# A change to a kernel

A Trainium2 kernel in Tile for eight cores. Each change is traced through the code before it is run; then its result is given, and at the end why.

## The inputs

From the reference program:

~~~python
kernel_name = 'mk_adj_ffn_d1_adj_r2_bdda69'
~~~

The reference program's inputs, by name, type and shape, before any split over the cores:

~~~text
x: bfloat16 [8192, 128]
adj: bfloat16 [8192, 8192]
L0_gnn_gcn_w: bfloat16 [128, 128]
L0_gnn_gcn_b: bfloat16 [128]
L0_gnn_ln_g: bfloat16 [128]
L0_gnn_ln_b: bfloat16 [128]
L0_gnn_w_in: bfloat16 [128, 512]
L0_gnn_conv_w: bfloat16 [256, 4]
L0_gnn_conv_b: bfloat16 [256]
L0_gnn_w_xp: bfloat16 [256, 40]
L0_gnn_w_dt: bfloat16 [8, 256]
L0_gnn_b_dt: bfloat16 [256]
L0_gnn_A_log: bfloat16 [256, 16]
L0_gnn_D_skip: bfloat16 [256]
L0_gnn_w_out: bfloat16 [256, 128]
L0_ffn_W_ih: bfloat16 [512, 128]
L0_ffn_W_hh: bfloat16 [512, 128]
L0_ffn_b_ih: bfloat16 [512]
L0_ffn_b_hh: bfloat16 [512]
L0_ffn_W_lin: bfloat16 [2, 128]
L0_ffn_b_lin: bfloat16 [2]
L0_ffn_fw_att: bfloat16 [1, 128]
L0_ffn_bw_att: bfloat16 [1, 128]
~~~

## The kernel

This version passes the check below.

~~~python
import numpy as np
import concourse.bass as bass
from concourse import masks, mybir
A = mybir.ActivationFunctionType
O = mybir.AluOpType
BF = mybir.dt.bfloat16
F32 = mybir.dt.float32
U32 = mybir.dt.uint32
G8 = [list(range(8))]
P = 128
NSEG = 4
NITER = 6
ADJ_BUFS = 3
ON_PE = [False] * 8 + [True] * 8
GATES = (0, 3, 1, 2)
EXP_LN = "natural_log_exp_and_others"
def input_shard_spec():
    return {}
class Stage:
    def __init__(self, work, after=(), done=None, lat=0.2, take=None, free=None, need=None, at=0.0):
        self.work, self.after, self.done, self.lat = work, after, done, lat
        self.take, self.free, self.need, self.at = take, free, need, at
class Planner:
    def __init__(self, start):
        self.free_at = {e: start for e in ("PE", "ACT", "DVE", "POOL", "SP", "DMA")}
        self.times = {}
        self.locked = {}
        self.streams = []
    def add(self, gen, prio, at=0.0):
        st = next(gen, None)
        if st is not None:
            self.streams.append([gen, prio, at, st])
    def start(self, e):
        gen, prio, at, st = e
        if any(k not in self.times for k in st.after):
            return None
        if (st.take and st.take in self.locked) or (st.need and st.need in self.locked):
            return None
        r = max([at, st.at] + [self.times[k] for k in st.after])
        return max(r, self.free_at[st.work[0][0]]), r
    def run(self):
        while self.streams:
            best = None
            for e in self.streams:
                t = self.start(e)
                if t is not None and (best is None or (t[0], e[1]) < best[0]):
                    best = ((t[0], e[1]), e, t[1])
            assert best is not None, [(e[1], e[3].after, e[3].take, e[3].need) for e in self.streams]
            _, e, r = best
            st = e[3]
            for eng, dur in st.work:
                b = max(self.free_at[eng], r)
                r = self.free_at[eng] = b + dur
                r += 0.2
            r += st.lat - 0.2
            e[2] = r
            if st.done:
                self.times[st.done] = r
            if st.take:
                self.locked[st.take] = True
            nxt = next(e[0], None)
            if st.free:
                self.locked.pop(st.free)
            if nxt is None:
                self.streams.remove(e)
            else:
                e[3] = nxt
class Kernel:
    def __init__(self, tc, ins, outs):
        self.tc, self.nc, self.ins, self.out = tc, tc.nc, ins, outs[0]
    def load_x(self, wp):
        nc = self.nc
        self.xl = wp.tile([P, 2, 2, 2, P], BF, name="xl")
        xv = self.ins["x"].rearrange("(h p r f) d -> p r h (f d)", h=2, p=P, r=8)
        for h in range(2):
            (nc.sync, nc.scalar)[h].dma_start(
                out=self.xl[:, h].rearrange("p b e d -> p (b e d)"),
                in_=xv[:, bass.ds(self.pid, 1), h].rearrange("p o f -> p (o f)"),
            )
        self.xo = wp.tile([P, NSEG, 2, P], BF, name="xo")
        self.ident = wp.tile([P, P], BF, name="ident")
        masks.make_identity(nc, self.ident[:])
        self.eps = wp.tile([P, 1], F32, name="eps")
        nc.gpsimd.memset(self.eps[:], 1e-5)
        nc.scalar.preload_act_table_set(EXP_LN)
        self.rows_in = wp.tile([16, P], BF, name="rows_in")
        nc.gpsimd.memset(self.rows_in[:], 0.0)
        self.ones_row = wp.tile([1, 512], BF, name="ones_row")
    def fetch(self, q, name, shape, src, dtype=BF):
        t = self.wp.tile(shape, dtype, name=name)
        q.dma_start(out=t[:] if len(src.shape) == len(shape) else t[:].rearrange("p a b -> p (a b)"), in_=src)
        return t
    def load_consts_early(self):
        nc, ins, get = self.nc, self.ins, self.fetch
        g = lambda k: ins["L0_gnn_" + k]
        f = lambda k: ins["L0_ffn_" + k]
        row = lambda ap: ap.unsqueeze(0)
        ac, po = nc.scalar, nc.gpsimd
        R = self.rows_in
        self.gcn_w = get(ac, "gcn_w", [P, P], g("gcn_w")[:, :])
        self.gcn_b = get(ac, "gcn_b", [1, P], row(g("gcn_b")[:]))
        ac.dma_start(out=R[0:1], in_=row(g("ln_g")[:]))
        ac.dma_start(out=R[1:2], in_=row(g("ln_b")[:]))
        ac.dma_start(out=R[2:4], in_=g("D_skip").rearrange("(m p) -> m p", p=P))
        ac.dma_start(out=R[4:5], in_=f("fw_att")[:, :])
        ac.dma_start(out=R[5:6], in_=f("bw_att")[:, :])
        ac.dma_start(out=R[6:8], in_=f("W_lin")[:, :])
        flat = g("A_log").rearrange("c n -> (c n)")
        for m in range(2):
            ac.dma_start(
                out=R[8 + 2 * m : 10 + 2 * m],
                in_=flat[bass.ds(self.pid * 256 + m * 2048, 256)].rearrange("(h l) -> h l", h=2),
            )
        self.w_in = get(po, "w_in", [P, 512], g("w_in")[:, :])
        self.cw = get(po, "cw", [1, 1024], row(g("conv_w")[:, :].rearrange("c k -> (c k)")))
        self.w_xp = get(po, "w_xp", [P, 2, 40], g("w_xp").rearrange("(m p) k -> p m k", p=P))
        self.w_dt = get(po, "w_dt", [8, 256], g("w_dt")[:, :])
        self.conv_row = get(po, "conv_row", [1, 256], row(g("conv_b")[:]))
        self.dt_row = get(po, "dt_row", [1, 256], row(g("b_dt")[:]))
    def load_consts_late(self):
        nc, ins, get = self.nc, self.ins, self.fetch
        g = lambda k: ins["L0_gnn_" + k]
        po = nc.gpsimd
        po.memset(self.ones_row[:], 1.0)
        oh = np.zeros((32, 4, 8, 16), np.float32)
        for t in range(4):
            for c in range(8):
                oh[8 * t + c, t, c, :] = 1.0
        tab = nc.inline_tensor(oh.reshape(32, 512), name="oh_tab")
        self.oh = get(po, "oh", [32, 4, P], tab[:, :])
        tab = nc.inline_tensor(
            np.ascontiguousarray(oh.reshape(32, 4, 128).transpose(2, 1, 0)).reshape(128, 128), name="ohT_tab"
        )
        self.ohT = get(po, "ohT", [P, 4, 32], tab[:, :])
        self.w_out = get(po, "w_out", [P, 2, P], g("w_out").rearrange("(m p) d -> p m d", p=P))
    def load_consts_last(self):
        nc, ins, get = self.nc, self.ins, self.fetch
        f = lambda k: ins["L0_ffn_" + k]
        row = lambda ap: ap.unsqueeze(0)
        po = nc.gpsimd
        xv = ins["x"].rearrange("(s r j p) d -> s p r j d", s=NSEG, r=8, j=2)
        for s in range(NSEG):
            yield Stage([("POOL", 0.7), ("DMA", 0.4)])
            po.dma_start(
                out=self.xo[:, s],
                in_=xv[s][:, bass.ds(self.gpid, 1)].rearrange("p r j d -> p (r j) d"),
            )
        yield Stage([("POOL", 0.7), ("DMA", 0.8)])
        self.wih = get(po, "wih", [P, 4, P], f("W_ih").rearrange("(g p) d -> p g d", p=P))
        yield Stage([("POOL", 0.7), ("DMA", 0.8)])
        self.whh = get(po, "whh", [P, 4, P], f("W_hh").rearrange("(g p) d -> p g d", p=P))
        yield Stage([("POOL", 1.0)])
        self.lb2 = self.wp.tile([2, 512], BF, name="lb2")
        po.dma_start(out=self.lb2[0:1], in_=row(f("b_ih")[:]))
        po.dma_start(out=self.lb2[1:2], in_=row(f("b_hh")[:]))
        yield Stage([("POOL", 1.0)], lat=3.0, done="last")
        self.blin = get(po, "blin", [P, 2], row(f("b_lin")[:]).to_broadcast([P, 2]))
        n = np.arange(32)
        before = (n[None, None, :] < (np.arange(4)[None, :] * 8 + np.arange(8)[:, None])[:, :, None]).astype(np.float32)
        tab = nc.inline_tensor(before.reshape(8, 128), name="before_tab")
        self.before = get(po, "before", [P, 4, 32], tab[bass.ds(self.gpid, 1), :].to_broadcast([P, P]), F32)
    def prep_vectors(self, wp, pp):
        nc = self.nc
        ps = pp.tile([P, 8, P], BF, name="tp")
        nc.tensor.transpose(ps[:, 0, 0:16], self.rows_in[:], self.ident[0:16, 0:16])
        self.vec = wp.tile([P, 16], F32, name="vec")
        nc.scalar.activation(self.vec[:], ps[:, 0, 0:16], A.Copy)
        place = dict(ln_g=(0, 1), ln_b=(1, 1), D=(2, 2), fw=(4, 1), bw=(5, 1), W0=(6, 1), W1=(7, 1), alog=(8, 4))
        self.v = {k: self.vec[:, a : a + w] for k, (a, w) in place.items()}
    def prep_weights(self, wp, pp):
        nc = self.nc
        w_xp = self.w_xp
        self.wk = wp.tile([P, 4, 256], BF, name="wk")
        for h in range(2):
            cs = pp.tile([P, 512], F32, name="rep")
            nc.tensor.matmul(
                cs[:], self.ones_row[:, 0:P], self.cw[:, h * 512 : h * 512 + 512], start=True, stop=True
            )
            nc.vector.tensor_mul(
                self.wk[:, :, h * P : h * P + P],
                self.w_in[:, h * P : h * P + P].unsqueeze(1).to_broadcast([P, 4, P]),
                cs[:].rearrange("p (c k) -> p k c", k=4),
            )
        ps = pp.tile([P, 8, P], BF, name="tp")
        for m in range(2):
            nc.tensor.transpose(ps[0:8, m], w_xp[:, m, 0:8], self.ident[:])
        xpT = wp.tile([8, 2, P], BF, name="xpT")
        nc.vector.tensor_copy(xpT[:], ps[0:8, 0:2])
        self.wc = wp.tile([P, 2, 256], BF, name="wc")
        pw = pp.tile([P, 512], F32, name="misc", bufs=1)
        for m in range(2):
            nc.tensor.matmul(pw[:, m * 256 : m * 256 + 256], xpT[:, m], self.w_dt[:], start=True, stop=True)
        nc.vector.tensor_copy(self.wc[:].rearrange("p m c -> p (m c)"), pw[:])
        self.Aneg = wp.tile([P, 4], F32, name="Aneg")
        nc.scalar.activation(self.Aneg[:], self.v["alog"], A.Exp)
        nc.vector.tensor_scalar(self.Aneg[:], self.Aneg[:], -1.0, None, O.mult)
    def prep_lstm(self, wp, pp):
        nc = self.nc
        self.wihT = wp.tile([P, 4, P], BF, name="wihT")
        self.whhT = wp.tile([P, 4, P], BF, name="whhT")
        for key, dst in (("wih", self.wihT), ("whh", self.whhT)):
            yield Stage([("PE", 0.25), ("ACT", 0.5)], after=["last"])
            src = getattr(self, key)
            ps = pp.tile([P, 8, P], BF, name="tp")
            for k in range(4):
                nc.tensor.transpose(ps[:, k], src[:, GATES[k]], self.ident[:])
            nc.scalar.activation(dst[:], ps[:, 0:4], A.Copy)
        yield Stage([("POOL", 1.0)])
        e = nc.gpsimd
        self.ones2 = wp.tile([2, 512], BF, name="ones2")
        e.memset(self.ones2[:], 1.0)
        self.thr = wp.tile([P, 1], F32, name="thr")
        e.tensor_sub(self.thr[:], self.blin[:, 0:1], self.blin[:, 1:2])
        self.fmb = wp.tile([P, 1], F32, name="fmb")
        e.tensor_sub(self.fmb[:], self.v["fw"], self.v["bw"])
        nfw = wp.tile([P, 1], F32, name="nfw")
        e.tensor_scalar(nfw[:], self.v["fw"], -1.0, None, O.mult)
        self.diag = {}
        for key, sc in (("2", 2.0), ("nfw", nfw[:]), ("fmb", self.fmb[:])):
            yield Stage([("POOL", 0.65)])
            t = wp.tile([P, P], BF, name="diag" + key)
            e.tensor_scalar(t[:], self.ident[:], sc, None, O.mult)
            self.diag[key] = t
        yield Stage([("POOL", 0.9)])
        self.W1c = wp.tile([P, P], BF, name="W1c")
        e.tensor_copy(self.W1c[:], self.v["W1"].to_broadcast([P, P]))
        self.W0c = wp.tile([P, P], BF, name="W0c")
        e.tensor_scalar(self.W0c[:], self.v["W0"].to_broadcast([P, P]), -1.0, None, O.mult)
    def rstd(self, out, var):
        nc = self.nc
        nc.scalar.activation(out, var, A.Ln, bias=self.eps[:])
        nc.scalar.activation(out, out, A.Exp, scale=-0.5)
    def norm_x(self, sp, dst):
        nc, tc = self.nc, self.tc
        xl = self.xl[:].rearrange("p h b e d -> p (h b e) d")
        dv = dst[:].rearrange("p h (r b) e d -> p h r (b e d)", r=8)
        mine = sp.tile([P, 8, P], BF, name="xn_mine", bufs=1)
        mv = sp.tile([P, 8, 2], F32, name="mv", bufs=1)
        rs = sp.tile([P, 8], F32, name="rs8", bufs=1)
        with tc.collective(replica_groups=G8, shared_outs=[dst[:]], sems=1) as cc:
            (r,) = cc.sems
            n = 0
            for h in range(2):
                sl = slice(4 * h, 4 * h + 4)
                for i in range(4 * h, 4 * h + 4):
                    st = sp.tile([P, 6], F32, name="st", bufs=4)
                    nc.vector.bn_stats(st[:], xl[:, i])
                    nc.vector.bn_aggr(mv[:, i], st[:])
                self.rstd(rs[:, sl], mv[:, sl, 1])
            for h in range(2):
                sl = slice(4 * h, 4 * h + 4)
                for i in range(4 * h, 4 * h + 4):
                    (nc.gpsimd if i % 4 == 3 else nc.vector).tensor_scalar(
                        mine[:, i], xl[:, i], mv[:, i, 0:1], rs[:, i : i + 1], O.subtract, O.mult
                    )
                n += cc.remote_dma_broadcast_einops(
                    dv[:, h], mine[:, sl].rearrange("p i d -> p (i d)"), remote_sem=r, repeat="R p f -> S p R f"
                )
            cc.wait_inc(r, n, acquire=[dst[:]])
    def load_adj(self, n):
        nc = self.nc
        s, j, h = n // 4, n // 2 % 2, n % 2
        cols = slice(h * 4096, h * 4096 + 4096)
        raw = self.pools["adj"].tile([P, 4096], BF, name="raw")
        if ON_PE[n]:
            av = self.ins["adj"].rearrange("(s r j p) k -> s j r p k", s=NSEG, r=8, j=2)
            nc.sync.dma_start(
                out=raw[:], in_=av[s][j][bass.ds(self.pid, 1), :, cols].rearrange("r p k -> (r p) k")
            )
        else:
            av = self.ins["adj"].rearrange("(s r j g p) k -> s j r p g k", s=NSEG, r=8, j=2, g=4)
            for a in range(4):
                lo = h * 4096 + a * 1024
                nc.sync.dma_start(
                    out=raw[32 * a : 32 * a + 32].rearrange("p (g k) -> p g k", g=4),
                    in_=av[s][j][bass.ds(self.pid, 1), :, :, lo : lo + 1024].rearrange("r p g k -> (r p) g k"),
                )
        self.raws[n] = raw
    def adj_loads(self):
        for n in range(ADJ_BUFS, 16):
            yield Stage(
                [("SP", 0.4 if ON_PE[n] else 1.6), ("DMA", 3.18)], after=["flip%d" % (n - ADJ_BUFS)],
                done="raw%d" % n, lat=2.2,
            )
            self.load_adj(n)
    def adj_flips(self):
        nc = self.nc
        unit = 0
        for n in range(16):
            after = ["raw%d" % n] + (["used%d" % (n - 3)] if n >= 3 else [])
            if ON_PE[n]:
                for i in range(4):
                    if unit >= 2:
                        after.append("unit%d" % (unit - 2))
                    on_dve = self.plan.free_at["DVE"] + 1.0 < self.plan.free_at["ACT"]
                    yield Stage(
                        [("PE", 0.5), ("DVE", 0.65) if on_dve else ("ACT", 0.95)], after=after, done="unit%d" % unit
                    )
                    if i == 0:
                        raw = self.raws.pop(n)
                        aT = self.aTs[n] = self.pools["adjT"].tile([P, 4096], BF, name="aT")
                        rv = raw[:].rearrange("p (k b e) -> p b e k", b=16, e=2)
                    ps = self.pools["psum"].tile([P, 8, P], BF, name="tp")
                    for k in range(8):
                        nc.tensor.transpose(ps[:, k], rv[:, i * 4 + k // 2, k % 2], self.ident[:])
                    dst, src = aT[:, i * 1024 : i * 1024 + 1024], ps[:].rearrange("p k r -> p (k r)")
                    if on_dve:
                        nc.vector.tensor_copy(dst, src)
                    else:
                        nc.scalar.activation(dst, src, A.Copy)
                    self.plan.times["aT%d.%d" % (n, i)] = self.plan.times["unit%d" % unit]
                    unit += 1
            else:
                for i in range(2):
                    yield Stage([("DVE", 1.2)], after=after, done="half%d.%d" % (n, i))
                    if i == 0:
                        raw = self.raws.pop(n)
                        aT = self.aTs[n] = self.pools["adjT"].tile([P, 4096], BF, name="aT")
                    sl = slice(i * 2048, i * 2048 + 2048)
                    nc.vector.transpose(
                        out=aT[:, sl].bitcast(U32).rearrange("p (q r) -> p q r", r=32),
                        in_=raw[:, sl].bitcast(U32).rearrange("p (g c b) -> p g b c", g=2, c=32),
                    )
                for i in range(4):
                    self.plan.times["aT%d.%d" % (n, i)] = self.plan.times["half%d.1" % n]
            self.plan.times["flip%d" % n] = self.plan.times["aT%d.3" % n]
    def adj_products(self):
        nc = self.nc
        for n in range(16):
            blk, h = n // 2, n % 2
            for i in range(4):
                last = h == 1 and i == 3
                yield Stage(
                    [("PE", 0.55)] + ([("ACT", 0.25)] if last else []), after=["aT%d.%d" % (n, i), "xn"],
                    done="agg%d" % blk if last else "used%d" % n if i == 3 else None,
                )
                aT = self.aTs[n]
                if h + i == 0:
                    agg = self.pools["psum"].tile([P, P], F32, name="agg", bufs=1)
                for k in range(8):
                    b, e = i * 4 + k // 2, k % 2
                    if ON_PE[n]:
                        moving = aT[:, (2 * b + e) * P : (2 * b + e) * P + P]
                    else:
                        moving = aT[:].rearrange("p (g b r e) -> p b e g r", g=4, b=16, r=32)[:, b, e]
                    nc.tensor.matmul(
                        agg[:], self.xn[:, h, b, e], moving, start=h + i + k == 0, stop=last and k == 7
                    )
                if last:
                    aggT = self.pools["work"].tile([P, P], BF, name="aggT", bufs=4)
                    nc.scalar.activation(aggT[:], agg[:], A.Copy)
                    self.plan.times["used%d" % n] = self.plan.times["agg%d" % blk]
                    self.plan.add(self.rows(blk, aggT), 3)
    def rows(self, b, aggT):
        nc = self.nc
        sp, pp = self.pools["work"], self.pools["psum"]
        s, j = b // 2, b % 2
        if j == 0:
            self.hT[s] = self.pools["seg"].tile([P, 4 + 256], BF, name="hT")
        hT = self.hT[s]
        yield Stage([("PE", 0.15), ("ACT", 0.25)], after=["agg%d" % b], need="misc")
        hp = pp.tile([P, 512], F32, name="misc", bufs=1)
        nc.tensor.matmul(hp[:, 0:P], aggT[:], self.gcn_w[:], start=True, stop=False)
        nc.tensor.matmul(hp[:, 0:P], self.ones_row[:, 0:P], self.gcn_b[:], start=False, stop=True)
        hr = sp.tile([P, P], F32, name="hr", bufs=3)
        nc.scalar.activation(hr[:], hp[:, 0:P], A.Relu)
        yield Stage([("DVE", 0.5)])
        st = sp.tile([P, 6], F32, name="st", bufs=4)
        mv = sp.tile([P, 2], F32, name="mv1", bufs=3)
        nc.vector.bn_stats(st[:], hr[:])
        nc.vector.bn_aggr(mv[:], st[:])
        yield Stage([("ACT", 0.45)])
        rs = sp.tile([P, 1], F32, name="rs1", bufs=3)
        self.rstd(rs[:], mv[:, 1:2])
        yield Stage([("DVE", 0.3)])
        hn = sp.tile([P, P], BF, name="hn", bufs=3)
        nc.vector.tensor_scalar(hn[:], hr[:], mv[:, 0:1], rs[:], O.subtract, O.mult)
        yield Stage([("PE", 0.1), ("ACT", 0.4)], done="hT%d" % b)
        ps = pp.tile([P, 8, P], BF, name="tp")
        nc.tensor.transpose(ps[:, 0], hn[:], self.ident[:])
        nc.scalar.activation(
            hT[:, 4 + j * P : 4 + j * P + P], ps[:, 0], A.Identity, bias=self.v["ln_b"], scale=self.v["ln_g"]
        )
        if j == 1:
            self.plan.add(self.front(s), 2)
    def front(self, s):
        nc, tc = self.nc, self.tc
        sp, pp, seg = self.pools["work"], self.pools["psum"], self.pools["seg"]
        yield Stage(
            [("POOL", 1.0)], after=["hT%d" % (2 * s), "hT%d" % (2 * s + 1)], lat=1.8, take="front"
        )
        hT = self.hT.pop(s)
        edge = seg.tile([P, 9, 4], BF, name="edge")
        if s == 0:
            nc.vector.memset(edge[:, 0], 0.0)
        else:
            nc.gpsimd.tensor_copy(edge[:, 0], self.last_edge[:, 8])
        with tc.collective(replica_groups=G8, shared_outs=[edge[:, 1:9]], sems=1) as cc:
            (r,) = cc.sems
            n = cc.remote_dma_broadcast_einops(
                edge[:, 1:9], hT[:, 256:260], remote_sem=r, repeat="R p c -> S p R c"
            )
            cc.wait_inc(r, n, acquire=[edge[:, 1:9]])
        yield Stage([("POOL", 0.2)])
        nc.gpsimd.tensor_copy(hT[:, 0:4], edge[:, bass.ds(self.gpid, 1)].rearrange("p o c -> p (o c)"))
        self.last_edge = edge
        yield Stage([("PE", 1.5), ("ACT", 3.6)])
        sz = seg.tile([P, 2, 256], BF, name="sz")
        u = sp.tile([P, 2, 256], BF, name="u")
        flat = lambda t: t[:].rearrange("p m t -> p (m t)")
        zp = pp.tile([P, 512], F32, name="fr")
        for m in range(2):
            nc.tensor.matmul(
                zp[:, m * 256 : m * 256 + 256],
                self.w_in[:, 256 + m * P : 256 + m * P + P],
                hT[:, 4:260],
                start=True,
                stop=True,
            )
        xc = pp.tile([P, 512], F32, name="fr")
        for m in range(2):
            o = xc[:, m * 256 : m * 256 + 256]
            for k in range(4):
                nc.tensor.matmul(o, self.wk[:, k, m * P : m * P + P], hT[:, 1 + k : 257 + k], start=k == 0, stop=False)
            nc.tensor.matmul(o, self.conv_row[:, m * P : m * P + P], self.ones_row[:, 0:256], start=False, stop=True)
        nc.scalar.activation(flat(sz), zp[:], A.Silu)
        nc.scalar.activation(flat(u), xc[:], A.Silu)
        nc.scalar.preload_act_table_set(EXP_LN)
        yield Stage([("PE", 0.9), ("DVE", 0.65), ("ACT", 0.3)])
        dp = pp.tile([P, 512], F32, name="fr")
        for m in range(2):
            o = dp[:, m * 256 : m * 256 + 256]
            for k in range(2):
                nc.tensor.matmul(o, self.wc[:, k, m * P : m * P + P], u[:, k], start=k == 0, stop=False)
            nc.tensor.matmul(o, self.dt_row[:, m * P : m * P + P], self.ones_row[:, 0:256], start=False, stop=True)
        bc = pp.tile([P, 512], F32, name="fr")
        for k in range(2):
            nc.tensor.matmul(bc[0:32, 0:256], self.w_xp[:, k, 8:40], u[:, k], start=k == 0, stop=k == 1)
        sf = sp.tile([P, 512], F32, name="sf", bufs=1)
        nc.vector.tensor_scalar(sf[:], dp[:], 30.0, None, O.min)
        bcs = sp.tile([32, 256], BF, name="bcs")
        nc.scalar.activation(bcs[:], bc[0:32, 0:256], A.Copy)
        yield Stage([("ACT", 1.1)])
        nc.scalar.activation(sf[:], sf[:], A.Exp)
        nc.scalar.activation(sf[:], sf[:], A.Ln, bias=1.0)
        yield Stage([("DVE", 1.2)])
        dd = sp.tile([P, 2, 2, 256], BF, name="dd")
        half = lambda t: t[:].rearrange("p (m t) -> p m t", m=2)
        nc.vector.tensor_tensor(dd[:, :, 0], half(sf), half(dp), O.max)
        nc.vector.tensor_mul(dd[:, :, 1], dd[:, :, 0], u[:])
        yield Stage([("POOL", 1.2), ("DMA", 1.1)], lat=2.2, done="sent%d" % s, free="front")
        uds = seg.tile([P, 2, 256], BF, name="uds")
        rx = self.pools["dram"].tile([32, 2, 8, 256], BF, name="rx")
        bca = self.pools["dram"].tile([32, 8, 256], BF, name="bca")
        with tc.collective(replica_groups=G8, shared_outs=[rx[:], bca[:]], sems=1) as cc:
            (sem,) = cc.sems
            n = 0
            for m in range(2):
                n += cc.remote_dma_broadcast_einops(
                    rx[m * 16 : m * 16 + 16], dd[:, m], remote_sem=sem, rearrange="R (S q) v t -> S q v R t"
                )
            n += cc.remote_dma_broadcast_einops(bca[:], bcs[:], remote_sem=sem, repeat="R p t -> S p R t")
            cc.wait_inc(sem, n, acquire=[rx[:], bca[:]])
        self.ready[s] = (rx, bca, sz, uds)
        self.plan.add(self.scan_loads(s), 1)
        yield Stage([("DVE", 0.8)], done="uds%d" % s)
        for m in range(2):
            nc.vector.scalar_tensor_tensor(
                uds[:, m], u[:, m], self.v["D"][:, m : m + 1], sz[:, m], O.mult, O.mult
            )
    def scan_loads(self, s):
        nc = self.nc
        rx, bca, _, _ = self.ready[s]
        sp = self.pools["scan"]
        T = 2048
        old = ["scan%d.1" % (4 * s - 5)] if s >= 2 else []
        yield Stage([("SP", 0.4), ("DMA", 0.4)], after=["sent%d" % s] + old, done="dt%d" % s, lat=2.2)
        dt = sp.tile([32, T], BF, name="dt")
        nc.sync.dma_start(out=dt[:], in_=rx[:, 0].rearrange("c r t -> c (r t)"))
        rep = {}
        self.reps[s] = (dt, rep)
        self.plan.add(self.dtu_loads(s), 1)
        for key, lo in (("B", 0), ("C", 16)):
            yield Stage([("SP", 0.6), ("DMA", 1.6)], after=["sent%d" % s] + old, done="%s%d" % (key, s), lat=2.2)
            rep[key] = sp.tile([P, T], BF, name=key + "rep")
            nc.sync.dma_start(
                out=rep[key][:],
                in_=bca[lo : lo + 16].rearrange("n r t -> n (r t)").unsqueeze(0).to_broadcast([8, 16, T]),
            )
    def dtu_loads(self, s):
        rx = self.ready[s][0]
        for t in range(4):
            i = 4 * s + t
            after = ["sent%d" % s] + (["scan%d.1" % (i - 2)] if i >= 2 else [])
            yield Stage([("SP", 0.6), ("DMA", 1.6)], after=after, done="dtu%d" % i, lat=2.2)
            dtu = self.pools["scan"].tile([P, 2048], BF, name="dtu")
            self.nc.sync.dma_start(
                out=dtu[:],
                in_=rx[8 * t : 8 * t + 8, 1].rearrange("c r t -> c (r t)").unsqueeze(1).to_broadcast([8, 16, 2048]),
            )
            self.dtus[i] = dtu
    def decays(self):
        nc = self.nc
        for i in range(4 * NSEG):
            s, t = i // 4, i % 4
            for half in range(2):
                after = ["dt%d" % s] + (["scan%d.1" % (i - 2)] if i >= 2 else [])
                yield Stage([("PE", 0.45), ("ACT", 1.15)], after=after, done="dA%d.%d" % (i, half))
                dt = self.reps[s][0]
                if half == 0:
                    dA = self.dAs[i] = self.pools["scan"].tile([P, 2048], F32, name="dA")
                for c in range(2 * half, 2 * half + 2):
                    ps = self.pools["psum"].tile([P, 512], F32, name="rep")
                    nc.tensor.matmul(ps[:], self.oh[:, t], dt[:, c * 512 : c * 512 + 512], start=True, stop=True)
                    nc.scalar.activation(dA[:, c * 512 : c * 512 + 512], ps[:], A.Exp, scale=self.Aneg[:, t : t + 1])
    def inputs(self):
        for k in range(8 * NSEG):
            i, c = k // 2, k % 2
            after = ["dtu%d" % i, "B%d" % (i // 4)] + (["scan%d.%d" % ((k - 2) // 2, k % 2)] if k >= 2 else [])
            yield Stage([("DVE", 0.61)], after=after, done="mul%d.%d" % (i, c))
            dtu, B = self.dtus[i], self.reps[i // 4][1]["B"]
            sl = slice(c * 1024, c * 1024 + 1024)
            self.nc.vector.tensor_mul(dtu[:, sl], dtu[:, sl], B[:, sl])
    def scans(self):
        nc = self.nc
        sp = self.pools["scan"]
        for i in range(4 * NSEG):
            s, t = i // 4, i % 4
            for c in range(2):
                after = ["mul%d.%d" % (i, c), "dA%d.%d" % (i, c), "C%d" % s]
                if s and t >= 2:
                    after.append("sum%d" % (s - 1))
                yield Stage([("DVE", 2.22)], after=after, done="scan%d.%d" % (i, c))
                if c == 0:
                    h = sp.tile([P, 2048], BF, name="h")
                    hc = sp.tile([P, 2048], BF, name="hc", bufs=6)
                    self.chs.setdefault(s, []).append(hc)
                sl = slice(c * 1024, c * 1024 + 1024)
                init = h[:, 1023:1024] if c else (0.0 if s == 0 else self.state[:, t : t + 1])
                nc.vector.tensor_tensor_scan(
                    h[:, sl], self.dAs[i][:, sl], self.dtus[i][:, sl], init, O.mult, O.add
                )
                self.plan.add(self.outputs(i, c, h, hc), 1)
    def outputs(self, i, c, h, hc):
        nc = self.nc
        s, t = i // 4, i % 4
        on_dve = self.plan.free_at["POOL"] > self.plan.free_at["DVE"] + 3.0
        yield Stage(
            [("DVE", 0.62)] if on_dve else [("POOL", 2.15)], after=["scan%d.%d" % (i, c)], done="hc%d.%d" % (i, c)
        )
        sl = slice(c * 1024, c * 1024 + 1024)
        eng = nc.vector if on_dve else nc.gpsimd
        if c == 1 and s < NSEG - 1:
            eng.tensor_copy(self.state[:, t : t + 1], h[:, 2047:2048])
        eng.tensor_mul(hc[:, sl], h[:, sl], self.reps[s][1]["C"][:, sl])
        if t == 3 and c == 1:
            self.plan.add(self.back(s), 2 if s == NSEG - 1 else 4)
    def back(self, s):
        nc, tc = self.nc, self.tc
        sp, pp, seg = self.pools["work"], self.pools["psum"], self.pools["seg"]
        _, _, sz, uds = self.ready.pop(s)
        ch = self.chs.pop(s)
        hcs = ["hc%d.%d" % (4 * s + t, c) for t in range(4) for c in range(2)]
        yield Stage([("PE", 1.9), ("ACT", 0.6)], after=hcs + ["uds%d" % s], done="sum%d" % s, need="misc")
        yp = pp.tile([P, 512], F32, name="misc", bufs=1)
        for b in range(16):
            for t in range(4):
                nc.tensor.matmul(
                    yp[:, b * 32 : b * 32 + 32], ch[t][:, b * P : b * P + P], self.ohT[:, t], start=t == 0, stop=t == 3
                )
        ys = sp.tile([P, 8, 2, 32], BF, name="ys")
        nc.scalar.activation(ys[:].rearrange("p r j c -> p (r j c)"), yp[:], A.Copy)
        yield Stage([("POOL", 1.0), ("DMA", 0.4)], lat=2.2)
        yT = sp.tile([P, 8, 2, 32], BF, name="yT")
        with tc.collective(replica_groups=G8, shared_outs=[yT[:]], sems=1) as cc:
            (sem,) = cc.sems
            n = cc.remote_dma_broadcast_einops(
                yT[:].rearrange("p r j c -> p r (j c)"),
                ys[:].rearrange("p r j c -> p r (j c)"),
                remote_sem=sem,
                rearrange="R p S f -> S p R f",
            )
            cc.wait_inc(sem, n, acquire=[yT[:]])
        yield Stage([("POOL", 1.2)])
        tmp = sp.tile([P, 2, 2, P], BF, name="tmp", bufs=1)
        for m in range(2):
            for j in range(2):
                nc.gpsimd.tensor_copy(
                    tmp[:, m, j].rearrange("p (r q) -> p r q", r=8), yT[:, :, j, m * 16 : m * 16 + 16]
                )
        yield Stage([("PE", 0.25), ("DVE", 0.9)])
        ps = pp.tile([P, 8, P], BF, name="tp")
        for m in range(2):
            for j in range(2):
                nc.tensor.transpose(ps[:, m * 2 + j], tmp[:, m, j], self.ident[:])
        y2 = sp.tile([P, 2, 256], BF, name="y2")
        yv = ps[:, 0:4].rearrange("p (m j) t -> p m (j t)", m=2)
        nc.vector.tensor_mul(y2[:], yv, sz[:])
        nc.vector.tensor_add(y2[:], y2[:], uds[:])
        yield Stage([("PE", 0.5), ("DVE", 0.7)], take="misc")
        both = sp.tile([P, 2, 2, P], BF, name="both")
        x2 = pp.tile([P, 512], F32, name="misc", bufs=1)
        mv = sp.tile([P, 2, 2], F32, name="mv2")
        rs = sp.tile([P, 2], F32, name="rs2")
        for j in range(2):
            xj = x2[:, j * P : j * P + P]
            for m in range(2):
                nc.tensor.matmul(xj, y2[:, m, j * P : j * P + P], self.w_out[:, m], start=m == 0, stop=False)
            nc.tensor.matmul(xj, self.ident[:], self.xo[:, s, j], start=False, stop=True)
            st = sp.tile([P, 6], F32, name="st", bufs=4)
            nc.vector.bn_stats(st[:], xj)
            nc.vector.bn_aggr(mv[:, j], st[:])
        yield Stage([("ACT", 0.8)])
        self.rstd(rs[:], mv[:, :, 1])
        nc.scalar.activation(both[:, 0], x2[:, 0:256].rearrange("p (j d) -> p j d", j=2), A.Copy)
        yield Stage([("DVE", 0.6)], free="misc")
        for j in range(2):
            nc.vector.tensor_scalar(
                both[:, 1, j], x2[:, j * P : j * P + P], mv[:, j, 0:1], rs[:, j : j + 1], O.subtract, O.mult
            )
        yield Stage([("PE", 0.25), ("DVE", 0.6)])
        ps = pp.tile([P, 8, P], BF, name="tp")
        for j in range(2):
            for v in range(2):
                nc.tensor.transpose(ps[:, v * 2 + j], both[:, v, j], self.ident[:])
        snd = self.xT[:, s]
        nc.vector.tensor_copy(snd.rearrange("p v t -> p (v t)"), ps[:, 0:4].rearrange("p a t -> p (a t)"))
        yield Stage([("POOL", 1.0), ("DMA", 0.8)])
        dst = self.x2all[:, :, s * 2048 : s * 2048 + 2048].rearrange("p v (r t) -> p v r t", r=8)
        with tc.collective(replica_groups=G8, shared_outs=[dst], sems=1) as cc:
            (sem,) = cc.sems
            n = cc.remote_dma_broadcast_einops(dst, snd, remote_sem=sem, repeat="R p v t -> S p v R t")
            cc.wait_inc(sem, n, acquire=[dst])
    def lstm(self, lp, pp):
        nc, tc = self.nc, self.tc
        G = pp.tile([P, 2, 4, 512], F32, name="G", bufs=1)
        hold = [None, None]
        delta = [None, None]
        bnd = [None, None]
        last_E = [None, None]
        for it in range(NITER):
            E = lp.tile([P, 40, 2], F32, name="E", bufs=2)
            nc.gpsimd.memset(E[:, 0:1], 0.0)
            for hf in range(2):
                two = lambda ap: ap.rearrange("p (s t) -> p s t", s=2)
                for g in range(4):
                    o = two(G[:, hf, g])
                    if it == 0:
                        nc.tensor.matmul(o, self.wihT[:, g], self.xT[:, 2 * hf : 2 * hf + 2, 1], start=True, stop=False)
                        nc.tensor.matmul(
                            G[:, hf, g], self.lb2[:, GATES[g] * P : GATES[g] * P + P], self.ones2[:], start=False, stop=True
                        )
                    else:
                        nc.tensor.matmul(
                            o, self.whhT[:, g], delta[hf][:, :, 0:256], start=False, stop=True, skip_group_check=True
                        )
                io = lp.tile([P, 2, 512], BF, name="io")
                sf = lp.tile([P, 512], F32, name="sf")
                tg = lp.tile([P, 512], BF, name="tg")
                nc.scalar.activation(tg[:], G[:, hf, 3], A.Tanh)
                nc.scalar.activation(io[:], G[:, hf, 0:2], A.Sigmoid)
                nc.scalar.activation(sf[:], G[:, hf, 2], A.Sigmoid)
                nc.vector.tensor_mul(tg[:], tg[:], io[:, 0])
                c = lp.tile([P, 2, 256], F32, name="c")
                for k in range(2):
                    sl = slice(k * 256, k * 256 + 256)
                    init = bnd[hf][:, k, 1:2] if it else 0.0
                    nc.vector.tensor_tensor_scan(c[:, k], sf[:, sl], tg[:, sl], init, O.mult, O.add)
                th = lp.tile([P, 2, 256], BF, name="th")
                nc.scalar.activation(th[:], c[:], A.Tanh)
                H = lp.tile([P, 2, 256], BF, name="H%d" % hf)
                nc.vector.tensor_mul(H[:], th[:], two(io[:, 1]))
                D = lp.tile([P, 2, 257], BF, name="D%d" % hf)
                if it:
                    nc.vector.tensor_sub(D[:, :, 1:257], H[:], hold[hf][:])
                else:
                    nc.vector.tensor_copy(D[:, :, 1:257], H[:])
                hold[hf] = H
                delta[hf] = D
                snd = lp.tile([P, 2, 2], F32, name="snd%d" % hf)
                nc.gpsimd.tensor_copy(snd[:, :, 0:1], H[:, :, 255:256])
                nc.gpsimd.tensor_copy(snd[:, :, 1:2], c[:, :, 255:256])
                dst = E[:, 1 + hf * 16 : 17 + hf * 16].rearrange("p (s r) v -> p s r v", s=2)
                with tc.collective(replica_groups=G8, shared_outs=[dst], sems=1) as cc:
                    (sem,) = cc.sems
                    n = cc.remote_dma_broadcast_einops(dst, snd[:], remote_sem=sem, repeat="R p s v -> S p s R v")
                    cc.wait_inc(sem, n, acquire=[dst])
                old = bnd[hf]
                bnd[hf] = lp.tile([P, 2, 2], F32, name="bnd%d" % hf)
                nc.vector.tensor_copy(
                    bnd[hf][:],
                    E[:, bass.ds(self.vpid + 16 * hf, 16)].rearrange("p (s r) v -> p s r v", s=2)[:, :, 0],
                )
                if it:
                    nc.vector.tensor_sub(D[:, :, 0:1], bnd[hf][:, :, 0:1], old[:, :, 0:1])
                else:
                    nc.vector.tensor_copy(D[:, :, 0:1], bnd[hf][:, :, 0:1])
        self.H = hold
        self.D = delta
    def attention(self, lp, pp):
        nc, tc = self.nc, self.tc
        w = lp.tile([P, 4, 256], BF, name="w", bufs=1)
        inc = lp.tile([P, 4, 256], BF, name="inc", bufs=1)
        tot = lp.tile([P, 4], F32, name="tot", bufs=1)
        one = lp.tile([P, 256], BF, name="one", bufs=1)
        nc.gpsimd.memset(one[:], 1.0)
        for hf in range(2):
            H = self.H[hf]
            ps = pp.tile([P, 2, 256], F32, name="lg", bufs=2)
            nc.tensor.matmul(ps[:], self.W1c[:], H[:], start=True, stop=False)
            nc.tensor.matmul(ps[:], self.W0c[:], H[:], start=False, stop=True)
            nc.vector.scalar_tensor_tensor(w[:, 2 * hf : 2 * hf + 2], ps[:], self.thr[:], H[:], O.is_gt, O.mult)
            for k in range(2):
                s = 2 * hf + k
                nc.vector.tensor_tensor_scan(inc[:, s], one[:], w[:, s], 0.0, O.mult, O.add)
        nc.vector.reduce_sum(tot[:], w[:], axis=mybir.AxisListType.X)
        tots = lp.tile([P, 4, 8], F32, name="tots", bufs=1)
        with tc.collective(replica_groups=G8, shared_outs=[tots[:]], sems=1) as cc:
            (sem,) = cc.sems
            n = cc.remote_dma_broadcast_einops(tots[:], tot[:], remote_sem=sem, repeat="R p s -> S p s R")
            cc.wait_inc(sem, n, acquire=[tots[:]])
        tv = tots[:].rearrange("p s r -> p (s r)")
        m8 = lp.tile([P, 4, 32], F32, name="m8", bufs=1)
        nc.vector.tensor_mul(m8[:], tv.unsqueeze(1).to_broadcast([P, 4, 32]), self.before[:])
        off = lp.tile([P, 4], F32, name="off", bufs=1)
        al = lp.tile([P, 1], F32, name="al", bufs=1)
        nc.vector.reduce_sum(off[:], m8[:], axis=mybir.AxisListType.X)
        nc.vector.reduce_sum(al[:], tv, axis=mybir.AxisListType.X)
        nc.vector.tensor_mul(al[:], al[:], self.v["bw"])
        nc.vector.tensor_scalar(off[:], off[:], self.fmb[:], al[:], O.mult, O.add)
        cb = lp.tile([P, 4, P], BF, name="cb", bufs=1)
        nc.vector.tensor_copy(cb[:], off[:].unsqueeze(2).to_broadcast([P, 4, P]))
        po = pp.tile([P, 4, 2, P], F32, name="po", bufs=1)
        res = lp.tile([P, 4, 2, P], BF, name="res", bufs=1)
        for s in range(4):
            H = self.H[s // 2][:, s % 2]
            for j in range(2):
                for i, (l, r) in enumerate(
                    (
                        (self.xT[:, s, 0], self.ident),
                        (H, self.diag["2"]),
                        (w[:, s], self.diag["nfw"]),
                        (inc[:, s], self.diag["fmb"]),
                    )
                ):
                    nc.tensor.matmul(po[:, s, j], l.rearrange("p (t j) -> p j t", j=2)[:, j], r[:], start=i == 0, stop=False)
                nc.tensor.matmul(po[:, s, j], cb[:, s], self.ident[:], start=False, stop=True)
        nc.vector.tensor_copy(res[:, 0:2], po[:, 0:2])
        nc.scalar.activation(res[:, 2:4], po[:, 2:4], A.Copy)
        fin = lp.tile([P, 4, 8, 2 * P], BF, name="fin", bufs=1)
        with tc.collective(replica_groups=G8, shared_outs=[fin[:]], sems=1) as cc:
            (sem,) = cc.sems
            n = cc.remote_dma_broadcast_einops(
                fin[:], res[:].rearrange("p s j d -> p s (j d)"), remote_sem=sem, repeat="R p s f -> S p s R f"
            )
            cc.wait_inc(sem, n, acquire=[fin[:]])
        nc.sync.dma_start(
            out=self.out.rearrange("(s r p j) d -> p (s r) (j d)", s=4, r=8, j=2),
            in_=fin[:].rearrange("p s r f -> p (s r) f"),
        )
    def prep(self, wp, pp):
        yield Stage([("PE", 0.1), ("ACT", 0.1)], at=26.0)
        self.prep_vectors(wp, pp)
        yield Stage([("PE", 1.0), ("DVE", 2.2), ("ACT", 0.1)], at=28.0)
        self.prep_weights(wp, pp)
    def pipeline(self, wp, pp):
        plan = self.plan = Planner(18.0)
        plan.free_at["DMA"] = 27.6
        plan.free_at["POOL"] = 21.0
        plan.times["xn"] = 28.0
        for n in range(ADJ_BUFS):
            plan.times["raw%d" % n] = (18.0, 21.0, 26.0)[n]
        self.load_consts_late()
        plan.add(self.prep(wp, pp), 2)
        plan.add(self.adj_loads(), 6)
        plan.add(self.adj_flips(), 6)
        plan.add(self.adj_products(), 5)
        plan.add(self.decays(), 1)
        plan.add(self.inputs(), 0)
        plan.add(self.scans(), 1)
        plan.add(self.load_consts_last(), 9)
        plan.add(self.prep_lstm(wp, pp), 9)
        plan.run()
    def run(self):
        nc, tc = self.nc, self.tc
        self.pid = nc.partition_id()
        self.vpid = self.gpid = self.pid
        self.aTs = {}
        self.raws, self.hT, self.ready, self.reps, self.dtus, self.dAs, self.chs = {}, {}, {}, {}, {}, {}, {}
        with tc.sbuf_pool(name="w", bufs=1) as wp, tc.tile_pool(name="keep", bufs=1, space=bass.MemoryType.DRAM) as kp:
            self.x2all = kp.tile([P, 2, 8192], BF, name="x2all")
            self.xT = wp.tile([P, NSEG, 2, 256], BF, name="xT")
            self.state = wp.tile([P, 4], F32, name="state")
            with (
                tc.sbuf_pool(name="xn", bufs=1) as xp,
                tc.sbuf_pool(name="adj", bufs=ADJ_BUFS) as ap,
                tc.sbuf_pool(name="adjT", bufs=3) as atp,
                tc.sbuf_pool(name="work", bufs=2) as sp,
                tc.sbuf_pool(name="seg", bufs=4) as seg,
                tc.sbuf_pool(name="scan", bufs=2) as scp,
                tc.tile_pool(name="dram", bufs=2, space=bass.MemoryType.DRAM) as dp,
                tc.psum_pool(name="ps", bufs=2) as pp,
                tc.manual_schedule(),
            ):
                self.pools = dict(adj=ap, adjT=atp, work=sp, seg=seg, scan=scp, dram=dp, psum=pp)
                self.xn = xp.tile([P, 2, 16, 2, P], BF, name="xn")
                self.wp = wp
                self.load_x(wp)
                self.load_consts_early()
                for n in range(ADJ_BUFS):
                    self.load_adj(n)
                self.norm_x(sp, self.xn)
                self.pipeline(wp, pp)
            with tc.sbuf_pool(name="lstm", bufs=2) as lp:
                with tc.psum_pool(name="ps2", bufs=1) as pp, tc.manual_schedule():
                    self.lstm(lp, pp)
                with tc.psum_pool(name="ps3", bufs=1) as pp:
                    self.attention(lp, pp)
def kernel(tc, ins, outs):
    Kernel(tc, ins, outs).run()
~~~

## The check

Each version is built for the chip and then run in the instruction-level simulator with its race detector on. The run must end, and the outputs must be finite and agree with the reference within bounds. A version can fail by a data race, a semaphore race, a deadlock, NaN or inf, wrong values, a read of memory that it has not written, or a refusal by the build. The simulator fills memory that was never written with NaN and refuses most reads of bytes that still belong to an earlier tile. Tile gives a tile its slot at its first write; tiles of one tag take their slots in the order in which the code first writes them, while other ready work may be reordered; a deadlock over slots is found when the kernel is built.

## Change 1, to the kernel above

~~~diff
--- before.py
+++ after.py
@@ -26,12 +26,12 @@
         self.times = {}
         self.locked = {}
         self.streams = []
-    def add(self, gen, prio, at=0.0):
+    def add(self, gen, prio, chained=True):
         st = next(gen, None)
         if st is not None:
-            self.streams.append([gen, prio, at, st])
+            self.streams.append([gen, prio, 0.0, st, chained])
     def start(self, e):
-        gen, prio, at, st = e
+        gen, prio, at, st, _ = e
         if any(k not in self.times for k in st.after):
             return None
         if (st.take and st.take in self.locked) or (st.need and st.need in self.locked):
@@ -53,7 +53,8 @@
                 r = self.free_at[eng] = b + dur
                 r += 0.2
             r += st.lat - 0.2
-            e[2] = r
+            if e[4]:
+                e[2] = r
             if st.done:
                 self.times[st.done] = r
             if st.take:
@@ -358,7 +359,7 @@
         if j == 0:
             self.hT[s] = self.pools["seg"].tile([P, 4 + 256], BF, name="hT")
         hT = self.hT[s]
-        yield Stage([("PE", 0.15), ("ACT", 0.25)], after=["agg%d" % b], need="misc")
+        yield Stage([("PE", 0.15), ("ACT", 0.25)], after=["agg%d" % b], need="misc", take="rows%d" % (b % 3))
         hp = pp.tile([P, 512], F32, name="misc", bufs=1)
         nc.tensor.matmul(hp[:, 0:P], aggT[:], self.gcn_w[:], start=True, stop=False)
         nc.tensor.matmul(hp[:, 0:P], self.ones_row[:, 0:P], self.gcn_b[:], start=False, stop=True)
@@ -375,7 +376,7 @@
         yield Stage([("DVE", 0.3)])
         hn = sp.tile([P, P], BF, name="hn", bufs=3)
         nc.vector.tensor_scalar(hn[:], hr[:], mv[:, 0:1], rs[:], O.subtract, O.mult)
-        yield Stage([("PE", 0.1), ("ACT", 0.4)], done="hT%d" % b)
+        yield Stage([("PE", 0.1), ("ACT", 0.4)], done="hT%d" % b, free="rows%d" % (b % 3))
         ps = pp.tile([P, 8, P], BF, name="tp")
         nc.tensor.transpose(ps[:, 0], hn[:], self.ident[:])
         nc.scalar.activation(
@@ -462,7 +463,7 @@
             n += cc.remote_dma_broadcast_einops(bca[:], bcs[:], remote_sem=sem, repeat="R p t -> S p R t")
             cc.wait_inc(sem, n, acquire=[rx[:], bca[:]])
         self.ready[s] = (rx, bca, sz, uds)
-        self.plan.add(self.scan_loads(s), 1)
+        self.plan.add(self.scan_loads(s), 1, False)
         yield Stage([("DVE", 0.8)], done="uds%d" % s)
         for m in range(2):
             nc.vector.scalar_tensor_tensor(
@@ -479,7 +480,6 @@
         nc.sync.dma_start(out=dt[:], in_=rx[:, 0].rearrange("c r t -> c (r t)"))
         rep = {}
         self.reps[s] = (dt, rep)
-        self.plan.add(self.dtu_loads(s), 1)
         for key, lo in (("B", 0), ("C", 16)):
             yield Stage([("SP", 0.6), ("DMA", 1.6)], after=["sent%d" % s] + old, done="%s%d" % (key, s), lat=2.2)
             rep[key] = sp.tile([P, T], BF, name=key + "rep")
@@ -487,16 +487,16 @@
                 out=rep[key][:],
                 in_=bca[lo : lo + 16].rearrange("n r t -> n (r t)").unsqueeze(0).to_broadcast([8, 16, T]),
             )
-    def dtu_loads(self, s):
-        rx = self.ready[s][0]
-        for t in range(4):
-            i = 4 * s + t
+    def dtu_loads(self):
+        for i in range(4 * NSEG):
+            s, t = i // 4, i % 4
             after = ["sent%d" % s] + (["scan%d.1" % (i - 2)] if i >= 2 else [])
             yield Stage([("SP", 0.6), ("DMA", 1.6)], after=after, done="dtu%d" % i, lat=2.2)
             dtu = self.pools["scan"].tile([P, 2048], BF, name="dtu")
             self.nc.sync.dma_start(
                 out=dtu[:],
-                in_=rx[8 * t : 8 * t + 8, 1].rearrange("c r t -> c (r t)").unsqueeze(1).to_broadcast([8, 16, 2048]),
+                in_=self.ready[s][0][8 * t : 8 * t + 8, 1]
+                .rearrange("c r t -> c (r t)").unsqueeze(1).to_broadcast([8, 16, 2048]),
             )
             self.dtus[i] = dtu
     def decays(self):
@@ -558,7 +558,7 @@
     def back(self, s):
         nc, tc = self.nc, self.tc
         sp, pp, seg = self.pools["work"], self.pools["psum"], self.pools["seg"]
-        _, _, sz, uds = self.ready.pop(s)
+        _, _, sz, uds = self.ready[s]
         ch = self.chs.pop(s)
         hcs = ["hc%d.%d" % (4 * s + t, c) for t in range(4) for c in range(2)]
         yield Stage([("PE", 1.9), ("ACT", 0.6)], after=hcs + ["uds%d" % s], done="sum%d" % s, need="misc")
@@ -772,12 +772,13 @@
             plan.times["raw%d" % n] = (18.0, 21.0, 26.0)[n]
         self.load_consts_late()
         plan.add(self.prep(wp, pp), 2)
-        plan.add(self.adj_loads(), 6)
-        plan.add(self.adj_flips(), 6)
-        plan.add(self.adj_products(), 5)
-        plan.add(self.decays(), 1)
-        plan.add(self.inputs(), 0)
-        plan.add(self.scans(), 1)
+        plan.add(self.adj_loads(), 6, False)
+        plan.add(self.adj_flips(), 6, False)
+        plan.add(self.adj_products(), 5, False)
+        plan.add(self.decays(), 1, False)
+        plan.add(self.inputs(), 0, False)
+        plan.add(self.dtu_loads(), 1, False)
+        plan.add(self.scans(), 1, False)
         plan.add(self.load_consts_last(), 9)
         plan.add(self.prep_lstm(wp, pp), 9)
         plan.run()
~~~

### Trace

1. The diff, hunk by hunk.
 - `Planner.add`: `at` goes, `chained=True` comes; a stream is now `[gen, prio, 0.0, st, chained]`, and `start` unpacks five fields.
 - `Planner.run`: `e[2] = r` runs only `if e[4]`.
 - `rows`: first stage gains `take="rows%d" % (b % 3)`, last gains `free`; tags `hr`, `mv1`, `rs1`, `hn` (3 slots each) and PSUM `misc` lie between.
 - `front`: `scan_loads(s)` is added unchained.
 - `scan_loads`: no longer adds `dtu_loads`.
 - `dtu_loads`: one stream over i = 0..15, tag `dtu` (2 slots), DRAM source `self.ready[s][0]`.
 - `back`: `self.ready[s]` replaces `pop`.
 - `pipeline`: six streams become unchained, `dtu_loads` is added once.

2. Python consistency. No printed call passes `at=` to `add`, so the renamed parameter breaks none. `e[3] = nxt` still addresses the stage, since `st` stays at index 3. The assertion reads `e[1]` and `e[3]`, both unmoved. `adj_flips` reads `self.plan.free_at` at its first `next`; `plan = self.plan = Planner(18.0)` precedes it. Closed.

3. What does chaining carry? `e[2]` enters only `r = max([at, st.at] + ...)`, a planned time. A stream's stages still come out in sequence, because the generator gives one stage at a time. Hence `after`, `take`, `need` and `free` still hold, while order between streams that only planned time supplied may shift. The question for every tag: is the last reader of the tile `bufs` back emitted before the new first write?

4. Adjacency. `raw` has 3 slots: load n waits for `flip%d` of n-3, set after the last transpose of raw n-3 has been written out. For n=3 that is flip0, for n=15 flip12. `aT` has 3 slots: flip n carries `used%d` of n-3, given with or after the matmuls reading it. For odd n, `times["used%d" % n]` is set in the last body. `agg` has one slot, and its copy is in the same stream before the next start. Each `tp` use writes and drains within one stage. These close on keys.

5. `rows`. Could `hr` of block 3 be taken while block 0 still has readers to come? Block 3 tries to take `rows0`; block 0 frees it only after the body of its transpose stage. Block 4 needs `rows1`, block 7 needs `rows1` again after block 4 frees it. Could block 1 finish before block 0 and upset a three-slot ring? Both have priority 3 and pass the same engines; ties go to the earlier list entry by the strict `<`. Block 0 stays ahead. `hp` is written and read in one stage while `need="misc"` keeps `back` away.

6. `aggT` has 4 slots and its reader is the first `rows` stage, now delayable by the lock. Block 4's copy needs block 0's GCN matmul emitted, block 7's needs block 3's. Rows 3 waits only for rows 0 and `misc`. Blocks 0 to 3 pass before the scans fill DVE: raw3 to raw7 land near 33 to 46 by the 3.18 plan, while the first scan needs a whole `front` of about 17 plus loads, near 58. Rows 4 to 6 may later wait on DVE, but agg7 replaces aggT of block 3, already read. No cycle.

7. `dtu_loads`. dtu0 and dtu1 need `sent0`; dtu2 also needs `scan0.1`; dtu15 needs `sent3` and `scan13.1`. The scan is the last reader of dtu(i-2), after the multiply. Is `self.ready[s]` set at the read? `sent` is marked and the body that executes `self.ready[s] = (...)` runs in the same planner turn. Would the old `pop` have hurt? It is gone, so dict lifetime closes too.

8. `scan_loads` without chaining. `dt` and `Brep` of s=2 wait for `scan3.1`; decays and multiplies of segment 0 come before it. `Crep` differs: its last reader is `outputs(3, 1)`, the stage done `hc3.1`, which `old` does not name. Chaining used to put C some 6 later; now C may follow the scan by about 1.2. Does that occur? C also needs `sent2`. Fronts are serial through `take="front"`, about 17 each, so sent2 is about sent0+34, while segment 0 ends about sent0+28. For s=3, sent3 is about sent0+51 or more against segment 1 ending about sent0+51. This one is near. If C came first, the SP DMA would wait for a GpSimd multiply that depends on the scan and on C(1), not on that SP entry, so the queues form no cycle. Whether the builder minds that order cannot be settled from the printed lines.

9. `h` has 2 slots, and `scans` names no `hc` key. Can `scan(i+2,0)` precede `outputs(i)`? With unchained multiplies DVE becomes gapless, and at a tie scans beat outputs by list position; an output on DVE could then be overtaken into a cycle. Test `on_dve`: it needs POOL more than 3 ahead of DVE. At that moment DVE stands at the scan's end, 2.22 ahead of its start, while a POOL booking is at most 2.15 past its own start. The condition is not met in this flow, so outputs go to POOL. There they have priority 1, wait at most roughly one booking, and `scan(i+2,0)` is about 5.7 after `scan(i,1)`. The order stands. `state` has four tiles of distance; t>=2 also has `sum`.

10. `hc` has 6 slots: tile 6 replaces tile 0 and needs `sum0`; tile 14 replaces 8 and needs `sum2`. `dA`: tile i waits for `scan(i-2).1`. `u`: `uds(s)` precedes front(s+1)'s later DVE stages by list order, hence u(s+2). DRAM `rx`: rx(1) is last read by dtu7 after `scan5.1`, about sent0+40.

11. Starved `back`. Its middle stages hold `misc` and wait on DVE at priority 4. `sum(s+1)` then waits for `misc`, scans with t>=2 of segment s+2 wait for that sum, and DVE falls idle, so the holder proceeds and frees. Stages that begin on PE are picked by PE time, so `tmp` (one slot) is drained promptly. No planner deadlock.

12. Constants. `wk`, `wc`, `Aneg` come from `prep` at 28; products start at 28 with priority 5 against 2, so `prep` goes first. `xo` is loaded on POOL from about 21, long before `back`. Arithmetic is unchanged, so values should not move.

13. Weighing: no operand, shape or semaphore changes; the change alters emission order and, where `plan.free_at` chooses it, possibly the engine. The key-protected tags hold, and the new lock protects the three-slot row tiles. The riskiest access is the early `Crep` write against `outputs`; `after=["sent%d" % s] + old` together with serial fronts puts it late, though timing carries part of that. A slot deadlock at build is the residual fault. The forecast is a pass.

Verdict before the run: it passes the check (chance of passing: 77 in 100).

### Result

The version passed the check.

## Why change 1 passed

A near version deadlocked:

~~~text
concourse.bass_interp.DeadlockException: Deadlock detected!
Tile hr_1679 (needed by I-1680, InstActivation from kernel.py::367) is waiting for a slot of tag 'hr' (without tag= or offset=, a tile's tag is its name) of pool 'work' (bufs=3); all of that tag's slots are held by hr_1225, hr_1415, hr_984.
Tile rep_1699 (needed by I-1700, InstMatmult from kernel.py::515) is waiting for a slot of tag 'rep' (without tag= or offset=, a tile's tag is its name) of pool 'ps' (bufs=2); all of that tag's slots are held by rep_1690, rep_1693.
[cut]
~~~

From that version to this one (the hunks that bear on the fault; 2 others are left out):

~~~diff
--- before.py
+++ after.py
@@ -360,5 +360,5 @@
             self.hT[s] = self.pools["seg"].tile([P, 4 + 256], BF, name="hT")
         hT = self.hT[s]
-        yield Stage([("PE", 0.15), ("ACT", 0.25)], after=["agg%d" % b], need="misc")
+        yield Stage([("PE", 0.15), ("ACT", 0.25)], after=["agg%d" % b], need="misc", take="rows%d" % (b % 3))
         hp = pp.tile([P, 512], F32, name="misc", bufs=1)
         nc.tensor.matmul(hp[:, 0:P], aggT[:], self.gcn_w[:], start=True, stop=False)
@@ -377,5 +377,5 @@
         hn = sp.tile([P, P], BF, name="hn", bufs=3)
         nc.vector.tensor_scalar(hn[:], hr[:], mv[:, 0:1], rs[:], O.subtract, O.mult)
-        yield Stage([("PE", 0.1), ("ACT", 0.4)], done="hT%d" % b)
+        yield Stage([("PE", 0.1), ("ACT", 0.4)], done="hT%d" % b, free="rows%d" % (b % 3))
         ps = pp.tile([P, 8, P], BF, name="tp")
         nc.tensor.transpose(ps[:, 0], hn[:], self.ident[:])
@@ -481,5 +481,4 @@
         rep = {}
         self.reps[s] = (dt, rep)
-        self.plan.add(self.dtu_loads(s), 1, False)
         for key, lo in (("B", 0), ("C", 16)):
             yield Stage([("SP", 0.6), ("DMA", 1.6)], after=["sent%d" % s] + old, done="%s%d" % (key, s), lat=2.2)
@@ -489,8 +488,7 @@
                 in_=bca[lo : lo + 16].rearrange("n r t -> n (r t)").unsqueeze(0).to_broadcast([8, 16, T]),
             )
-    def dtu_loads(self, s):
-        rx = self.ready[s][0]
-        for t in range(4):
-            i = 4 * s + t
+    def dtu_loads(self):
+        for i in range(4 * NSEG):
+            s, t = i // 4, i % 4
             after = ["sent%d" % s] + (["scan%d.1" % (i - 2)] if i >= 2 else [])
             yield Stage([("SP", 0.6), ("DMA", 1.6)], after=after, done="dtu%d" % i, lat=2.2)
@@ -498,5 +496,6 @@
             self.nc.sync.dma_start(
                 out=dtu[:],
-                in_=rx[8 * t : 8 * t + 8, 1].rearrange("c r t -> c (r t)").unsqueeze(1).to_broadcast([8, 16, 2048]),
+                in_=self.ready[s][0][8 * t : 8 * t + 8, 1]
+                .rearrange("c r t -> c (r t)").unsqueeze(1).to_broadcast([8, 16, 2048]),
             )
             self.dtus[i] = dtu
~~~

The code decides this case, and the near version's message names the place. The weakest spot was the three-slot row tiles. `hr` has `bufs=3`, its first write is in the first `rows` stage, and `hn`, its last reader, is written three planned stages later on DVE. Unchained multiplies and scans (priorities 0 and 1) can fill DVE ahead of `rows` (priority 3), so with no key between the blocks a fourth can be planned before the oldest block's later stages have been emitted.

The message shows that state: `hr_1679` needs a slot while `hr_1225`, `hr_1415` and `hr_984` hold all three. The release then lies behind the write that waits: `rep_1690` and `rep_1693`, which ACT reads, are held too, so ACT appears to stand at that write. The rest of the cycle is cut from the message.

`take="rows%d" % (b % 3)` with `free=` on the last stage prevents it: block b cannot plan its first stage until block b-3 has planned its transpose stage, which follows the read of `hr` in the `hn` stage.

The near version also lets one `dtu_loads(s)` stream exist per segment. This version has one stream over all i, so `dtu` tiles are first written in index order. The message printed does not name `dtu`; that it was also at fault is not shown, as part of the message is cut.

On a chip. No chip run of this version is shown, and a pass in the simulator leaves that open.

The trace in hindsight. The forecast was right; step 5 decided it, with `rows0` held from block 0's first stage to its transpose. Step 2 is false in saying that `adj_flips` reads `self.plan.free_at` at its first `next`: `ON_PE[0]` is False, so the first `next` stops at the DVE stage without that read, and the slip changes nothing. Step 6 is right that agg7 replaces aggT of block 3, as the tag has four slots, but its claim that blocks 0 to 3 all pass before the scans rests on estimated times. Step 12's "POOL from about 21" and steps 8, 9 and 10 rest on estimated times too. The pass settles that `Crep` and `h` found slots in this schedule; it does not show that keys, rather than timing, keep them safe.

To carry over. When a planner change lets streams be emitted earlier, check for each tag of n slots that a printed key makes tile k+n wait until the last reader of tile k is emitted; where only planned times do so, count the open tiles.
